# A change to a kernel

A Trainium2 kernel in raw Bass. Each change is traced through the code before it is run; then its result is given, and at the end why.

## The inputs

From the reference program:

~~~python
kernel_name = 'mk_gnn_ffn_d4_gnn_r16_95bd05'
~~~

The reference program's inputs, by name, type and shape:

~~~text
x: float32 [3125, 256]
src: int32 [50000]
dst: int32 [50000]
edge_attr_256: float32 [50000, 256]
L0_gnn_W_lin: float32 [256, 256]
L0_gnn_b_lin: float32 [256]
L0_gnn_W_gat: float32 [256, 256]
L0_gnn_attn_l: float32 [8, 32]
L0_gnn_attn_r: float32 [8, 32]
L0_gnn_gat_bias: float32 [256]
L0_ffn_router_w: float32 [32, 256]
L0_ffn_router_b: float32 [32]
L0_ffn_W1: float32 [32, 256, 64]
L0_ffn_b1: float32 [32, 64]
L0_ffn_W2: float32 [32, 64, 256]
L0_ffn_b2: float32 [32, 256]
L1_gnn_W1: float32 [256, 256]
L1_gnn_b1: float32 [256]
L1_gnn_W2: float32 [256, 256]
L1_gnn_b2: float32 [256]
L1_gnn_W3: float32 [256, 256]
L1_gnn_b3: float32 [256]
L1_gnn_W4: float32 [8, 256]
L1_gnn_b4: float32 [8]
L1_gnn_W5: float32 [8, 256]
L1_gnn_b5: float32 [8]
L1_ffn_Wr: float32 [256, 8]
L1_ffn_br: float32 [8]
L1_ffn_W1: float32 [8, 256, 512]
L1_ffn_b1: float32 [8, 512]
L1_ffn_W2: float32 [8, 512, 256]
L1_ffn_b2: float32 [8, 256]
L1_ffn_gamma: float32 [256]
L1_ffn_beta: float32 [256]
L2_gnn_W1: float32 [4, 256, 512]
L2_gnn_b1: float32 [4, 512]
L2_gnn_bn1_gamma: float32 [4, 512]
L2_gnn_bn1_beta: float32 [4, 512]
L2_gnn_W2: float32 [4, 512, 256]
L2_gnn_b2: float32 [4, 256]
L2_gnn_bn2_gamma: float32 [4, 256]
L2_gnn_bn2_beta: float32 [4, 256]
L2_ffn_Wg: float32 [256, 8]
L2_ffn_bg: float32 [8]
L2_ffn_bias: float32 [8]
L2_ffn_W1: float32 [8, 256, 512]
L2_ffn_b1: float32 [8, 512]
L2_ffn_W2: float32 [8, 512, 256]
L2_ffn_b2: float32 [8, 256]
L3_gnn_W: float32 [256, 256]
L3_gnn_att_src: float32 [8, 32]
L3_gnn_att_dst: float32 [8, 32]
L3_gnn_bias: float32 [256]
L3_gnn_ln_gamma: float32 [256]
L3_gnn_ln_beta: float32 [256]
L3_ffn_attention_mask: float32 [8, 1, 1, 256]
L3_ffn_wr: float32 [256, 1]
L3_ffn_br: float32 [1]
L3_ffn_w1: float32 [256, 1024]
L3_ffn_b1: float32 [1024]
L3_ffn_w2: float32 [1024, 256]
L3_ffn_b2: float32 [256]
~~~

## The kernel

This version passes the check below. Parts that the changes do not touch are left out, as marked.

~~~python
from contextlib import ExitStack, contextmanager
import numpy as np
import concourse.bass as bass
from concourse import mybir
F32 = mybir.dt.float32
F32R = mybir.dt.float32r
I32 = mybir.dt.int32
U32 = mybir.dt.uint32
BF16 = mybir.dt.bfloat16
U16 = mybir.dt.uint16
U8 = mybir.dt.uint8
ALU = mybir.AluOpType
ACT = mybir.ActivationFunctionType
AX = mybir.AxisListType
ENGINE = mybir.EngineType
N, E, D = 3125, 50000, 256
P = 125
T = N // P
EP = 128
CS = -(-E // EP)
KD = D // 128
# ... lines 22 to 24 left out
RING = 64
LOOPS = CS // RING
S = -(-(CS + T - 1) // QUAD) * QUAD
# ... lines 28 to 31 left out
RUNS = 16
STRIPES = 4
RC = -(-CS // RUNS)
C = RUNS * RC
RUN = RC * EP
EPAD = C * EP
NOWHERE = 8192
BLOCKS = 8
BC = RUN // BLOCKS
PAIR = 2 * P
TH = -(-T // 2)
EH = TH * H
WINDOW = 2 * 128 - H
EDGE_COLS = 512
OWN_COLS = 256
GRP = 5
BODY_TILES = 3
SEAT_BODIES = 19
SEAT_TILES = SEAT_BODIES * BODY_TILES
SEATS = SEAT_TILES * P
UNIT = 5
STRIP = 25
STRIPS = N // STRIP
STRIP_STEPS = 516
STRIP_COLS = (T + 1) * STRIP
STRIP_SLOTS = 16
HOTS = 16
# ... lines 59 to 65 stand in the diff
BIG = 1e30
EPS = 1e-5
IN_PUT, IN_FILL, IN_MAX, IN_EXP, IN_SUM, IN_DIVIDE = 9, 14, 24, 7, 24, 22
# ... lines 69 to 86 left out
    def __init__(self, steps, loads=()):
        self.steps, self.loads, self.out, self.var_ready, self.root_ready = steps, loads, None, None, None
class Steps:
    def __init__(self, eng, sem):
        self.eng, self.sem, self.n, self.i, self.per = eng, sem, 0, None, 0
    def mark(self, ins):
        ins.then_inc(self.sem, 1)
        self.n += 1
        return self.n
    def value(self, n=None):
        n = self.n if n is None else n
        return n if self.i is None else self.i * self.per + n
    def wait(self, n=None):
        self.eng.wait_ge(self.sem, self.value(n))
    def then(self, ins):
        self.mark(ins)
        self.wait()
    @contextmanager
    def loop(self, count, per):
        start = self.n
        with self.eng.Fori(0, count) as i:
            self.i, self.per = i, per
            yield i
            assert self.n - start == per, (self.n - start, per)
        self.i, self.n = None, start + count * per
def at(i, n):
    return bass.ds(i * n, n)
class Stage:
# ... lines 115 to 122 left out
    def sb(self, name, shape, dt=F32):
        return self.ctx.enter_context(self.nc.sbuf_tensor(f"{self.name}_{name}", shape, dt))
    def ps(self, name, shape, dt=F32):
        return self.ctx.enter_context(self.nc.psum_tensor(f"{self.name}_{name}", shape, dt))
    def sem(self, name):
        number = self.g.first_sem + len(self.taken)
        self.taken.append(number)
        return self.ctx.enter_context(self.nc.semaphore(f"{self.name}_{name}", number))
    def sems(self, name, n):
        return [self.sem(f"{name}{i}") for i in range(n)]
    def gathers(self, n, count, first=0):
        numbers = range(first, first + n)
# ... lines 135 to 138 left out
    def dram(self, name, shape, dt=F32):
        return self.nc.dram_tensor(f"{self.name}_{name}", shape, dt, kind="Internal").ap()
# ... lines 141 to 183 left out
    return nc.s_assert_within(value, low, high, skip_runtime_bounds_check_because="the tables are clamped where they are made")
WIDE = 112
def in_two(eng, to, of, sem):
    for rows in (slice(0, WIDE), slice(WIDE, P)):
# ... lines 188 to 196 left out
def spread(ap, p=P):
    n = ap.shape[0]
    return bass.AP(ap.tensor, ap.offset, [[0, p], [1, n]])
def prepare(nc, g, A):
    with Stage(nc, g, "prep") as st:
        PS = S // 4
        thr = st.sb("thr", [T, 1])
        first_i = st.sb("first_i", [1, CS], I32)
        first = st.sb("first", [1, CS])
        ones = st.sb("ones", [T, 128])
# ... lines 207 to 218 left out
        base = st.sb("base", [PS, 4])
# ... lines 220 to 233 left out
        zeros = st.sb("zeros", [EP, C * H])
# ... lines 235 to 239 left out
        pid, window, head, head_f, pid_f, src_i, src_f, high, low_part, high_part, w1, w4 = prep_lookup(nc, g, st, A)
# ... lines 241 to 244 left out
        tabs_out, words_known, made = st.sem("tabs_out"), st.sem("words_known"), st.sem("made")
        spread_first, summed, dv, steps_known = st.sem("spread_first"), st.sem("summed"), st.sem("dv"), st.sem("steps_known")
        node_in, node_set, chunks_known, last_in, zeroed = st.gathers(GRP, T // GRP, 8)[0], st.sem("node_set"), st.sem("chunks_known"), st.sem("last_in"), st.sem("zeroed")
        end_ready, end_turned = st.sem("end_ready"), st.sem("end_turned")
        first_ready, past_ready, rows_ready, turned, wset = st.sem("first_ready"), st.sem("past_ready"), st.sem("rows_ready"), st.sem("turned"), st.sem("wset")
# ... lines 250 to 440 left out
        dv, var_ready, sd_ready = st.sem("dv"), st.sem("var_ready"), st.sem("sd_ready")
# ... lines 442 to 463 left out
                act.wait_ge(var_ready, 1)
                act.activation(sd[:], var[:], ACT.Sqrt, bias=eps[:]).then_inc(sd_ready, 1)
def gin(nc, g, A):
# ... lines 467 to 481 stand in the diff
            with st.block() as block:
                @block.vector
                def _(v):
                    x = g.x[:].rearrange("p t d -> p (t d)")
                    lows = low[:].rearrange("p t d -> p (t d)")
# ... lines 487 to 500 left out
                def _(act):
                    highs = high[:].rearrange("p t d -> p (t d)")
                    with act.Fori(0, T // GRP) as i:
                        for j in range(GRP):
                            act.wait_ge(normed, i * GRP + (j + 1))
                            act.activation(highs[:, at(i * GRP + j, D)], full[:, j, :], ACT.Copy).then_inc(rounded, 1)
                @block.sync
# ... lines 508 to 515 stand in the diff
                z1 = st.sb("z1", [128, F1, N])
                scale = st.sb("scale", [128, F1 + KD])
                shift = st.sb("shift", [128, F1 + KD])
                bias, gamma, beta = (cols[:, layer % 2, n, :] for n in range(3))
# ... lines 520 to 522 left out
class Many:
    def __init__(self, st):
        self.key_of = st.sb("key_of", [128, 128])
        self.node1 = st.sb("node1", [P, T])
        self.rest = st.sb("rest", [128, T, PC], F32R)
        self.keys = st.dram("keys", (P, T))
# ... lines 529 to 578 stand in the diff
    q.then(v.max(s.best[:, 8:16], s.key_left))
    q.mark(v.tensor_copy(s.slots[:, 0:16], s.best[:]))
    q.then(v.tensor_copy(s.slots[:, SLOTS:SLOTS + 16], s.best[:]))
    v.sem_inc(s.slots_ready, 1)
    v.wait_ge(s.slots_out, 1)
    q.mark(v.tensor_copy(many.key_of[:], s.spread[:, 0:128]))
    q.then(v.tensor_scalar(s.node[:], s.turned[:, 0:1], -1.0, 0.0, ALU.add, ALU.max))
    q.then(v.tensor_scalar(s.tile_i[:], s.node[:], 1.0 / P, None, ALU.mult))
    q.then(v.tensor_copy(s.tile_f[:], s.tile_i[:]))
    q.then(v.scalar_tensor_tensor(s.in_tile[:], s.tile_f[:], -float(P), s.node[:], ALU.mult, ALU.add))
# ... lines 589 to 597 stand in the diff
        cols = slice(i * GRP * PC, (i + 1) * GRP * PC)
        v.wait_ge(s.counts_in[i], s.counts_before[i] + 16 * GRP)
        if i != GRP - 1:
            v.wait_ge(rest_ready, i + 1)
        q.then(v.tensor_scalar(s.top, s.counts[:, cols].bitcast(I32), KEEP_TOP, None, ALU.bitwise_and))
        v.tensor_tensor(rest[:, cols], s.counts[:, cols], s.top.bitcast(F32), ALU.subtract).then_inc(rest_ready, 1)
    v.wait_ge(rest_ready, GRP)
    v.sem_inc(rest_ready, 1)
PARTS = ((0, 3), (3, 2))
W = 3 * P
UNITS = T // GRP * len(PARTS)
def nodes(i, h, offset=0):
    t0, n = PARTS[h]
    return bass.ds(i * (GRP * P) + (t0 * P + offset), n * P)
def for_parts_ahead(eng, ahead, behind):
    last = T // GRP - 1
    ahead(0, 0)
    with eng.Fori(0, last) as i:
        ahead(i, 1)
        behind(i, 0)
        ahead(i + 1, 0)
        behind(i, 1)
    ahead(last, 1)
    behind(last, 0)
    behind(last, 1)
def norm_affine(v, q, stat, mv, sd, scale, shift, gamma, beta, var_ready, sd_ready):
# ... lines 624 to 627 left out
    v.tensor_copy(sd[:], mv[:, :, 1]).then_inc(var_ready, 1)
    v.wait_ge(sd_ready, 1)
    q.then(v.reciprocal(scale, sd[:]))
# ... lines 631 to 672 stand in the diff
                def _(pool):
                    many_gathers(pool, s, adj, many)
            @block.vector
            def _(v):
                q = Steps(v, dv)
                q.then(v.memset(eps[:], EPS))
# ... lines 679 to 768 stand in the diff
    with Stage(nc, g, f"gin_down{layer}") as st:
        eps = st.sb("eps", [128, 1])
        stat = st.sb("stat", [128, KD, UNITS * 6])
        mv = st.sb("mv", [128, KD, 2])
        sd = st.sb("sd", [128, KD])
        zp = [[st.ps(f"zp{h}{d}", [128, 512]) for d in range(KD)] for h in range(2)]
        hid_ready, z_done, z_out = (st.sem(n) for n in ("hid_ready", "z_done", "z_out"))
        stats, dv, var_ready, sd_ready, w_in = (st.sem(n) for n in ("stats", "dv", "var_ready", "sd_ready", "w_in"))
        z1f, statf = z1[:].rearrange("p f n -> p (f n)"), stat[:].rearrange("p f c -> p (f c)")
        with st.block() as block:
# ... lines 779 to 784 left out
            def _(act):
                with act.Fori(0, T // GRP) as i:
                    for h in range(len(PARTS)):
                        for f in range(F1):
                            part = z1f[:, nodes(i, h, f * N)]
                            act.activation(part, part, ACT.Relu, scale=scale[:, f:f + 1], bias=shift[:, f:f + 1]).then_inc(hid_ready, 1)
# ... lines 791 to 818 left out
def gin_back(nc, g, last, layer, F1, z2, scale, shift, high, low):
    with Stage(nc, g, f"gin_back{layer}") as st:
        hid = st.sb("hid", [128, 2, KD, W])
        tp = [st.ps(f"tp{j}", [P, 512]) for j in range(GRP)]
        hid_ready, turned, put, rounded = (st.sem(n) for n in ("hid_ready", "turned", "put", "rounded"))
        z2f = z2[:].rearrange("p f n -> p (f n)")
        highs, lows = (a[:].rearrange("p t d -> p (t d)") for a in (high, low))
        with st.block() as block:
            @block.scalar
            def _(act):
                def norm(i, h):
                    t0, n = PARTS[h]
# ... lines 831 to 912 left out
def edge_logits(nc, g, name, el, logit, table, ring, ahead, extra=None):
    UNITS_ALL, AHEAD, LEAD, PICKS, GROUP, LOWS, HIGHS, FETCHES = BLOCKS * RUNS, 6, 4, 8, STRIPES, 8, 5, ahead.plan.in_logits
# ... lines 915 to 919 left out
        rest = st.sb("rest", [P, 2, 2, EH])
        pick = st.sb("pick", [EH, PICKS, BC])
        found = [st.ps(f"found{j}", [EH, 512]) for j in range(AHEAD)]
        joined = [st.ps(f"joined{j}", [128, 512]) for j in range(2)]
        hot_ready, looked_up, picked, added, put, mixed, extra_in = (
            st.sem(n) for n in ("hot_ready", "looked_up", "picked", "added", "put", "mixed", "extra_in"))
        lows_in, highs_in = st.sems("lows_in", LOWS), st.sems("highs_in", HIGHS)
        split, dv = st.sem("split"), st.sem("dv")
        ring.rows_in, ring.before = ring_gathers(st, ahead.plan)
# ... lines 929 to 1029 left out
def segment_scans(nc, g, name, values, op, out_f, out_b, ahead=None, fetches=0):
    inner, outer, empty = (ALU.add, ALU.max, -BIG) if op == "max" else (ALU.mult, ALU.add, 0.0)
    with Stage(nc, g, name) as st:
        gates = st.sb("gates", [128, 2])
        rows = st.sb("rows", [1, 4, 128])
# ... lines 1035 to 1039 left out
        dv, ends, turned, carried, spread_out = (st.sem(n) for n in ("dv", "ends", "turned", "carried", "spread_out"))
        first = st.sb("first", [128, RUN]) if out_b is None else None
# ... lines 1042 to 1100 left out
def edge_weights(nc, g, name, logit, weight, ahead, slope=None, mean=None, top=False):
# ... lines 1102 to 1106 left out
                dv, before_exp, exps = st.sem("dv"), st.sem("before_exp"), st.sem("exps")
# ... lines 1108 to 1146 left out
            turned, put, dv = st.sem("turned"), st.sem("put"), st.sem("dv")
# ... lines 1148 to 1169 left out
def sum_heads(nc, g, name, ring, weight, acc, ahead, edge=None, reload=None):
    WH = weight.shape[2]
    HELD, LAST, PLACES = 3, RUN - LOOPS * EDGE_COLS, RUNS // STRIPES
    PARTS = PLACES * EDGE_COLS // OWN_COLS
# ... lines 1174 to 1180 left out
        rows, loaded = ring.rows, st.sems("loaded", len(ahead.plan.places))
# ... lines 1182 to 1184 left out
        zeros = st.sb("zeros", [P, D + WH])
        part = st.ps("part", [128, SETS, 512])
        numbers = st.ps("numbers", [EP, 512])
        IN_PSUM, scales_in = 512 // WH, st.sem("scales_in")
        scales = st.ps("scales", [EP, 512])[:].rearrange("p (c w) -> p c w", w=WH)
        hot_ready, msg_ready, summed, empty, copied, cleared, back_in = (
            st.sem(n) for n in ("hot_ready", "msg_ready", "summed", "empty", "copied", "cleared", "back_in"))
# ... lines 1192 to 1310 left out
        kept = st.sem("kept")
        (sent,), (before,) = st.gathers(1, T)
# ... lines 1313 to 1376 left out
                def multiply(bank, turned_tiles, weights, ready, taken, done):
                    def stage(i, j):
                        pe.wait_ge(ready, i * GRP + j + 1)
                        pe.wait_ge(taken, i * GRP + max(j - 1, 0))
                        for k in range(KD):
                            mm = pe.matmul(bank[j % 2][:, 0:D], turned_tiles[:, j, k, :], weights[:, k, :], start=(k == 0), stop=(k == KD - 1))
                        mm.then_inc(done, 1)
                    return stage
# ... lines 1385 to 1422 left out
        ahead = Ahead(g, st0, "gat", table, PLAN)
# ... lines 1424 to 1429 left out
        ring = Ring(nc, g, st0, "ring", D + H)
# ... lines 1431 to 1466 left out
        ring = Ring(nc, g, st0, "ring", D + 2 * H)
# ... lines 1468 to 1521 left out
        c_in, dv = st.sem("c_in"), st.sem("dv")
# ... lines 1523 to 1543 left out
        rows, loaded = ring.rows, st.sems("loaded", len(ahead.plan.places))
# ... lines 1545 to 1548 left out
        zeros = st.sb("zeros", [P, D + 1])
        part = st.ps("part", [128, SETS, 512])
        numbers, numbered = st.ps("numbers", [EP, 512]), st.sem("numbered")
        hot_ready, mixed, summed, empty, copied = (st.sem(n) for n in ("hot_ready", "mixed", "summed", "empty", "copied"))
        chunk_of, chunks_in_place = st.sb("chunk_of", [1, S], I32), st.sem("chunks_in_place")
        own_in = st.sems("own_in", RING // 2 // QUAD)
        cleared = st.sem("cleared")
# ... lines 1556 to 1613 left out
        ring = Ring(nc, g, st0, "ring", D + 1)
        ahead = Ahead(g, st0, "edge", table, EDGE_PLAN)
# ... lines 1616 to 1638 left out
        rows = st.sb("rows", [P, T, D])
# ... lines 1640 to 1644 left out
        w_in, made, proj_done, proj_ready, dv, normed, x_turned, x_t_ready, kept, e_done, e_out, out = (
            st.sem(n) for n in ("w_in", "made", "proj_done", "proj_ready", "dv", "normed", "x_turned", "x_t_ready", "kept", "e_done", "e_out", "out"))
        (sent,), (before,) = st.gathers(1, T)
# ... lines 1648 to 1683 left out
                def put(i, j):
                    v.wait_ge(e_done, i * GRP + j + 1 + GRP)
                    v.tensor_copy(ends[:, bass.ds(i * GRP + j, 1), :].rearrange("p t h -> p (t h)"), ep[j % 2][:, 0:2 * H]).then_inc(e_out, 1)
# ... lines 1687 to 1715 left out
                def multiply(i, j):
                    pe.wait_ge(x_t_ready, i * GRP + j + 1)
                    pe.wait_ge(e_out, i * GRP + max(j - 1, 0))
                    for k in range(KD):
                        pe.matmul(ep[j % 2][:, 0:2 * H], x_t[:, j, k, :], proj[:, k, :], start=(k == 0), stop=False)
                    pe.matmul(ep[j % 2][:, 0:2 * H], one_row[:], const[:], start=False, stop=True).then_inc(e_done, 1)
# ... lines 1722 to 1738 left out
        w_in, normed, turned, x_t_ready, done, taken, own_put, alone_put, bent, x_added, dv = (
            st.sem(n) for n in ("w_in", "normed", "turned", "x_t_ready", "done", "taken", "own_put", "alone_put", "bent", "x_added", "dv"))
# ... lines 1741 to 1803 left out
                def multiply(i, j):
                    pe.wait_ge(x_t_ready, i * (2 * GRP) + (2 * j + 2 + 2))
                    pe.wait_ge(taken, i * (2 * GRP) + 2 * max(j - 1, 0))
                    for k in range(KD):
                        pe.matmul(sp_[j % 2][:], x_t[:, j, 0, k, :], w23[:, k, :], start=(k == 0), stop=(k == KD - 1))
                    for k in range(KD):
                        mm = pe.matmul(ap_[j % 2][:, 0:D], x_t[:, j, 1, k, :], w1[:, k, :], start=(k == 0), stop=(k == KD - 1))
                    mm.then_inc(done, 1)
# ... lines 1812 to 1820 left out
        part = st.sb("part", [128, GRP, KD, P])
        tp = [st.ps(f"tp{j}", [128, 512]) for j in range(2)]
        hp = [st.ps(f"hp{j}", [P, 512]) for j in range(2)]
        w_in, normed, turned, part_ready, kept, done, out = (
            st.sem(n) for n in ("w_in", "normed", "turned", "part_ready", "kept", "done", "out"))
# ... lines 1826 to 1841 left out
                def put(i, j):
                    v.wait_ge(done, i * GRP + j + 1 + GRP)
                    v.tensor_tensor(head_out[:, bass.ds(i * GRP + j, 1), :].rearrange("p t h -> p (t h)"), hp[j % 2][:, 0:width], b[:], ALU.add).then_inc(out, 1)
# ... lines 1845 to 1867 left out
                def multiply(i, j):
                    pe.wait_ge(part_ready, i * GRP + j + 1)
                    pe.wait_ge(out, i * GRP + max(j - 1, 0))
                    for k in range(KD):
                        mm = pe.matmul(hp[j % 2][:, 0:width], part[:, j, k, :], w[:, k, :], start=(k == 0), stop=(k == KD - 1))
                    mm.then_inc(done, 1)
# ... lines 1874 to 1884 left out
        hid_done, hid_ready, taken, put, dv = (st.sem(n) for n in ("hid_done", "hid_ready", "taken", "put", "dv"))
# ... lines 1886 to 1969 left out
        turn = st.sb("turn", [128, GRP, KD, P])
        tp = [st.ps(f"tp{j}", [128, 512]) for j in range(3)]
        hp = [st.ps(f"hp{j}", [P, 512]) for j in range(3)]
        w_in, normed, turned, turn_ready, kept, done, out = (
            st.sem(n) for n in ("w_in", "normed", "turned", "turn_ready", "kept", "done", "out"))
# ... lines 1975 to 1995 left out
                def put(i, j):
                    v.wait_ge(done, i * GRP + j + 1 + GRP)
                    v.tensor_tensor(logit[:, bass.ds(i * GRP + j, 1), :].rearrange("p t h -> p (t h)"), hp[j % 3][:, 0:width], b[:, 0, :],
                                    ALU.add).then_inc(out, 1)
# ... lines 2000 to 2019 left out
                def multiply(i, j):
                    pe.wait_ge(turn_ready, i * GRP + j + 1 + 2)
                    pe.wait_ge(out, i * GRP + j + 1)
                    for k in range(KD):
                        mm = pe.matmul(hp[j % 3][:, 0:width], turn[:, j, k, :], w[:, k, :], start=(k == 0), stop=(k == KD - 1))
                    mm.then_inc(done, 1)
# ... lines 2026 to 2036 left out
        dv, waited, gap_ready, exp_ready = (st.sem(n) for n in ("dv", "waited", "gap_ready", "exp_ready"))
# ... lines 2038 to 2634 left out
class Ahead:
    HELD = 8
    def __init__(self, g, st, name, table, plan):
        self.g, self.table, self.plan, self.taken, self.put = g, table, plan, 0, 0
        self.held = st.sb(f"{name}_held", [EP, self.HELD, D])
        counts = [len(self.plan.chunks[k::self.HELD]) for k in range(self.HELD)]
# ... lines 2641 to 2677 left out
    def place_free(self, eng, c, summed, known):
        old, q = c - RING, c // QUAD * QUAD
        eng.wait_ge(summed, eng.value_load(self.g.free_at[0:1, old:old + 1], min_val=1 + HOTS, max_val=old + 1 + T + HOTS))
# ... lines 2681 to 2689 left out
                                            in_offset=bass.IndirectOffsetOnAxis(ap=self.g.src_e[:, c:c + 1], axis=0),
                                            ).then_inc(ring.rows_in[c % RING // QUAD], 16)
def gather_first(pool, g, table, ring, c):
# ... lines 2693 to 2699 stand in the diff
        tile_s = st0.sb("tile_s", [EP, STRIP_STEPS], U16)
        numbers = st0.sb("numbers", [EP, STRIP_COLS], U16)
# ... lines 2702 to 2708 stand in the diff
    with Stage(nc, g, "adj_steps") as st:
        first_i = st.sb("first_i", [1, CS], I32)
        first = st.sb("first", [1, CS])
        thr = st.sb("thr", [STRIPS, 1])
        own = st.sb("own", [STRIPS, 1])
        ones = st.sb("ones", [STRIPS, 128])
# ... lines 2715 to 2722 left out
        base = st.sb("base", [PS, J])
# ... lines 2724 to 2741 left out
        firsts_in, made, first_ready, spread_first, past_ready, summed, end_ready, end_turned = (
            st.sem(n) for n in ("firsts_in", "made", "first_ready", "spread_first", "past_ready", "summed", "end_ready", "end_turned"))
        steps_known, tabs_out, tabs_in, rows_ready, turned, put, dv = (
# ... lines 2745 to 2748 left out
        with st.block() as block:
# ... lines 2750 to 2758 left out
            def _(pool):
                pool.iota(thr[:], pattern=[[0, 1]], base=STRIP, channel_multiplier=STRIP,
                          allow_small_or_imprecise_dtypes=True).then_inc(made, 1)
                pool.iota(own[:], pattern=[[0, 1]], base=0, channel_multiplier=1,
                          allow_small_or_imprecise_dtypes=True).then_inc(made, 1)
                pool.memset(ones[:], 1.0).then_inc(made, 1)
                pool.iota(kio[:], pattern=[[1, CS]], base=0, channel_multiplier=0,
                          allow_small_or_imprecise_dtypes=True).then_inc(made, 1)
                pool.iota(sio[:], pattern=[[1, J]], base=0, channel_multiplier=J,
                          allow_small_or_imprecise_dtypes=True).then_inc(made, 1)
                pool.iota(count[:], pattern=[[1, STRIP_COLS]], base=0, channel_multiplier=0,
                          allow_small_or_imprecise_dtypes=True).then_inc(made, 1)
# ... lines 2771 to 2792 left out
            def _(v):
# ... lines 2794 to 2826 left out
                for j in range(J):
                    v.wait_ge(src_in[j], src_before[j] + 16)
                    v.tensor_copy(src_f[:, j, :], src_rows[:, j, :]).then_inc(rows_ready, 1)
# ... lines 2830 to 2841 left out
                q.then(v.tensor_scalar(inside[:], place[:], 0.0, None, ALU.is_ge))
                q.mark(v.scalar_tensor_tensor(inside[:], place[:], float(STRIP), inside[:], ALU.is_lt, ALU.mult))
                q.then(v.scalar_tensor_tensor(far_s[:], hi_s[:], float(STRIP), place[:], ALU.mult, ALU.add))
                q.then(v.scalar_tensor_tensor(below[:], hi_s[:], -float(T + 1), inside[:], ALU.add, ALU.mult))
# ... lines 2846 to 2863 stand in the diff
            with eng.Fori(0, bodies) as i:
                for j in range(0, BODY, QUAD):
                    quad(i, j)
            for j in range(0, STRIP_STEPS - bodies * BODY, QUAD):
                quad(bodies, j)
        with st.block() as block:
            @block.vector
            def _(v):
                v.memset(none[:], 0.0).then_inc(empty, 1)
                v.memset(zeros[:], 0.0).then_inc(empty, 1)
                v.sem_inc(done, STRIP_SLOTS)
                def quad(i, j):
                    s, k = i * BODY + j, j % STRIP_SLOTS
                    v.wait_ge(done, i * BODY + (j + QUAD))
                    v.tensor_tensor(low[:, k:k + QUAD, :], numbers[:, 0:128].unsqueeze(1).to_broadcast([EP, QUAD, 128]),
                                    lo_s[:, bass.ds(s, QUAD)].unsqueeze(2).to_broadcast([EP, QUAD, 128]), ALU.is_equal).then_inc(hot_ready, 1)
                    v.tensor_tensor(far[:, k:k + QUAD, MAIN:], numbers[:, 0:STRIP].unsqueeze(1).to_broadcast([EP, QUAD, STRIP]),
                                    tile_s[:, bass.ds(s, QUAD)].unsqueeze(2).to_broadcast([EP, QUAD, STRIP]), ALU.is_equal).then_inc(hot_ready, 1)
# ... lines 2882 to 2893 stand in the diff
                    pe.wait_ge(hot_ready, i * (BODY // QUAD * (QUAD + 2)) + (j // QUAD + 1) * (QUAD + 2))
                    pe.wait_ge(cleared, (strips[QUAD - 1] & 127) + 1)
# ... lines 2896 to 2902 stand in the diff
            @block.scalar
# ... lines 2904 to 2924 stand in the diff
                    pool.tensor_tensor(own, own, g.ident[0:P, 0:P], ALU.add).then_inc(mixed, 1)
            @block.sync
            def _(sp):
# ... lines 2928 to 2939 stand in the diff
    sp.dma_start(cols[:, layer % 2, :, :], A["L2_gnn_cols"][layer]).then_inc(w_in, 16)
def row_stats(v, q, tools, rows, mean, rstd, turn):
    n = len(rows)
    q.mark(v.memset(tools.small[:, 5, 0:n], 0.0))
# ... lines 2944 to 2956 left out
    v.wait_ge(tools.root_ready, turn)
# ... lines 2958 to 2962 left out
def build(nc, A, out, layers):
    with ExitStack() as ctx:
# ... lines 2965 to 2970 left out
        g.adj_in = [ctx.enter_context(nc.semaphore(f"adj_in{q}", max(nc.free_semaphores))) for q in range(UNITS_HELD)]
        def sb(name, shape, dt=F32):
            return ctx.enter_context(nc.sbuf_tensor(name, shape, dt))
# ... lines 2974 to 3040 left out
~~~

## The check

Each version is built for the chip and then run in the instruction-level simulator with its race detector on. The run must end, and the outputs must be finite and agree with the reference within bounds. A version can fail by a data race, a semaphore race, a deadlock, NaN or inf, wrong values, a read of memory that it has not written, or a refusal by the build. The simulator fills memory that was never written with NaN and refuses most reads of bytes that still belong to an earlier tile. The race detector takes semaphore waits and drains, with what follows from them, as order. Queue order serves between TensorE's matmuls and transposes, except in the row-tile case below; on another engine it does not order a compute instruction's write after an earlier compute instruction's read, whatever the distance. It also counts as data races, when nothing orders them, two engines on one PSUM bank and 32-partition quadrant, reads included; two matmuls from different row tiles of one tiling mode into one bank and quadrant; and two Pool instructions in which different Q7 cores both read or both write the same 16 partitions, the cores being counted from each operand's start partition. A wait on an engine's compute instruction covers its earlier compute instructions. Most reads of SBUF or PSUM bytes last written under another tensor's name are refused, padding included.

## Change 1, to the kernel above

~~~diff
--- before.py
+++ after.py
@@ -59,7 +59,8 @@
 SETS = 4
 UNITS_HELD = T // UNIT
 PC = P + 1
-ADJ_GROUPS = T + 1
+UP_PARTS = ((0, 4), (4, 4), (8, 4), (12, 4), (16, 3), (19, 3), (22, 3))
+UP_SLOTS = 4
 EXACT = 4096
 SLOTS = 64
 KEEP_TOP = -4096
@@ -467,15 +468,15 @@
     L, EMB = A["L2_gnn_W1"].shape[0], A["L2_gnn_W1"].shape[2]
     F1 = EMB // 128
     with Stage(nc, g, "gin") as st0:
-        adj = st0.dram("adj", (T, 128, ADJ_GROUPS * PC))
+        adj = st0.dram("adj", (T, 128, T * PC))
         w1 = st0.sb("w1", [128, KD, EMB])
         w2 = st0.sb("w2", [128, F1, D])
         cols = st0.sb("cols", [128, 2, 3, F1 + KD])
-        adjacency(nc, g, A, adj)
+        many = Many(st0)
+        adjacency(nc, g, A, adj, many)
         high = st0.sb("high", [P, T, D], F32R)
         low = st0.sb("low", [P, T, D], F32R)
-        ring = st0.sb("ring", [128, UNITS_HELD, 3, UNIT * PC])
-        many = Many(st0)
+        ring = st0.sb("ring", [128, UP_SLOTS, 4, UNIT * PC])
         with Stage(nc, g, "gin_in") as st:
             full = st.sb("full", [P, GRP, D])
             normed, rounded, split, w_in = (st.sem(n) for n in ("normed", "rounded", "split", "w_in"))
@@ -508,8 +509,8 @@
                 def _(sp):
                     load_up(sp, A, 0, w1, w_in)
                     load_cols(sp, A, 0, cols, w_in)
-                    for q in range(UNITS_HELD):
-                        load_adjacency(sp, g, adj, ring, 0, 0, q)
+                    for number in range(UP_SLOTS):
+                        load_adjacency(sp, g, adj, ring, number)
                     sp.wait_ge(w_in, 32)
         for layer in range(L):
             with Stage(nc, g, f"gin_mlp{layer}") as st:
@@ -529,50 +530,36 @@
 def find_many(st, g, adj, many, z1, banks):
     s = Core()
     room = z1[:].rearrange("p f n -> p (f n)")
-    s.degrees = room[0:P, 0:T * P].rearrange("p (t c) -> p t c", c=P)
     s.key_row, s.key_left = room[0:1, N:2 * N], room[0:1, 2 * N:3 * N]
     s.counts = room[:, 2 * N:2 * N + T * PC]
+    small = room[:, 4 * N - 4 * P:]
     s.top = room[:, N - GRP * PC:N].bitcast(I32)
-    s.degree = st.sb("degree", [P, T])
-    s.key = st.sb("key", [P, T])
-    s.ones = st.sb("ones", [1, 128])
+    s.ones = small[0:1, 0:128]
     s.best = st.sb("best", [1, 16])
-    s.slots = st.sb("slots", [1, 128])
+    s.slots = small[0:1, 128:256]
     s.node = st.sb("node", [128, 1])
     s.tile_i = st.sb("tile_i", [128, 1], I32)
     s.tile_f = st.sb("tile_f", [128, 1])
     s.in_tile = st.sb("in_tile", [128, 1])
     s.below = st.sb("below", [128, 1])
-    s.steps = st.sb("steps", [128, T])
-    s.rows_f = st.sb("rows_f", [128, T])
-    s.rows = st.sb("row_list", [128, T], I32)
+    s.steps = small[:, 256:281]
+    s.rows_f = small[:, 281:306]
+    s.rows = small[:, 306:331].bitcast(I32)
     s.spread, s.turned = banks
-    s.made, s.degrees_in, s.key_ready, s.key_out, s.key_in, s.slots_ready, s.slots_out, s.rows_ready = (
-        st.sem(n) for n in ("made", "degrees_in", "key_ready", "key_out", "key_in", "slots_ready", "slots_out", "rows_listed"))
+    s.made, s.key_in, s.slots_ready, s.slots_out, s.rows_ready = (st.sem(n) for n in ("made", "key_in", "slots_ready", "slots_out", "rows_listed"))
     s.counts_in, s.counts_before = st.gathers(GRP, GRP)
     return s
-def many_loads(act, s, adj, many):
-    act.dma_start(s.degrees, adj[:, 0:P, T * PC:T * PC + P].rearrange("t p c -> p t c")).then_inc(s.degrees_in, 16)
-    act.wait_ge(s.key_ready, 1)
-    act.dma_start(many.keys, s.key[:]).then_inc(s.key_out, 16)
-    act.wait_ge(s.key_out, 16)
-    act.dma_start(s.key_row, many.keys.rearrange("(o p) t -> o (p t)", o=1)).then_inc(s.key_in, 16)
 def many_gathers(pool, s, adj, many):
-    pool.iota(many.node1[:], pattern=[[P, T]], base=1, channel_multiplier=1, allow_small_or_imprecise_dtypes=True).then_inc(s.made, 1)
-    pool.iota(s.steps[:], pattern=[[128 * ADJ_GROUPS, T]], base=0, channel_multiplier=0, allow_small_or_imprecise_dtypes=True).then_inc(s.made, 1)
-    pool.memset(s.ones[:], 1.0).then_inc(s.made, 1)
-    pool.memset(s.slots[:], 0.0).then_inc(s.made, 1)
+    pool.iota(s.steps, pattern=[[128 * T, T]], base=0, channel_multiplier=0, allow_small_or_imprecise_dtypes=True).then_inc(s.made, 1)
+    pool.memset(s.ones, 1.0).then_inc(s.made, 1)
+    pool.memset(s.slots, 0.0).then_inc(s.made, 1)
     pool.wait_ge(s.rows_ready, 1)
     rows = adj.rearrange("t p (s c) -> (t p s) c", c=PC)
     for t in (*range(T - GRP, T), *range(T - GRP)):
         pool.indirect_dma_start(out=s.counts[:, t * PC:(t + 1) * PC], out_offset=None, in_=rows,
                                 in_offset=bass.IndirectOffsetOnAxis(ap=s.rows[:, t:t + 1].bitcast(U32), axis=0)).then_inc(s.counts_in[t // GRP], 16)
 def many_slots(v, q, s, many):
-    v.wait_ge(s.made, 4)
-    v.wait_ge(s.degrees_in, 16)
-    by_node = s.degrees.rearrange("p t (n h) -> p h (t n)", h=STRIP)
-    q.then(v.tensor_reduce(s.degree[:], by_node, AX.X, ALU.add))
-    v.scalar_tensor_tensor(s.key[:], s.degree[:], float(EXACT), many.node1[:], ALU.is_ge, ALU.mult).then_inc(s.key_ready, 1)
+    v.wait_ge(s.made, 3)
     v.wait_ge(s.key_in, 16)
     q.then(v.max(s.best[:, 0:8], s.key_row))
     q.then(v.match_replace(s.key_left, s.best[:, 0:8], s.key_row, 0.0))
@@ -589,9 +576,9 @@
     q.then(v.tensor_scalar(s.below[:], s.in_tile[:], 0.0, None, ALU.is_lt))
     q.mark(v.tensor_tensor(s.tile_f[:], s.tile_f[:], s.below[:], ALU.subtract))
     q.then(v.scalar_tensor_tensor(s.in_tile[:], s.below[:], float(P), s.in_tile[:], ALU.mult, ALU.add))
-    q.then(v.scalar_tensor_tensor(s.in_tile[:], s.in_tile[:], float(ADJ_GROUPS), s.tile_f[:], ALU.mult, ALU.add))
-    q.then(v.tensor_scalar(s.rows_f[:], s.steps[:], s.in_tile[:, 0:1], None, ALU.add))
-    v.tensor_copy(s.rows[:], s.rows_f[:]).then_inc(s.rows_ready, 1)
+    q.then(v.scalar_tensor_tensor(s.in_tile[:], s.in_tile[:], float(T), s.tile_f[:], ALU.mult, ALU.add))
+    q.then(v.tensor_scalar(s.rows_f, s.steps, s.in_tile[:, 0:1], None, ALU.add))
+    v.tensor_copy(s.rows, s.rows_f).then_inc(s.rows_ready, 1)
 def many_rests(v, q, s, many, rest_ready):
     rest = many.rest[:].rearrange("p t c -> p (t c)")
     for i in (GRP - 1, *range(GRP - 1)):
@@ -631,42 +618,42 @@
     q.then(v.tensor_tensor(scale, scale, gamma, ALU.mult))
     q.then(v.tensor_tensor(shift, mv[:, :, 0], scale, ALU.mult))
     q.then(v.tensor_tensor(shift, beta, shift, ALU.subtract))
+def parts_ahead(ahead, behind):
+    ahead(0)
+    for p in range(1, len(UP_PARTS)):
+        ahead(p)
+        behind(p - 1)
+    behind(len(UP_PARTS) - 1)
 def gin_up(nc, g, A, layer, L, F1, high, low, many, adj, ring, w1, w2, cols, z1, bias, gamma, beta, scale, shift):
-    BODIES = T // GRP
+    ALL = len(UP_PARTS)
+    UNITS_ALL = ALL * UNITS_HELD
+    first = layer * UNITS_ALL
     with Stage(nc, g, f"gin_up{layer}") as st:
         eps = st.sb("eps", [128, 1])
-        turn = st.sb("turn", [128, 2, KD, W])
-        stat = st.sb("stat", [128, F1, UNITS * 6])
+        turn = st.sb("turn", [128, 2, KD, 4 * P])
+        stat = st.sb("stat", [128, F1, ALL * 6])
         mv = st.sb("mv", [128, F1, 2])
         sd = st.sb("sd", [128, F1])
+        chosen = st.sb("chosen", [P, 2, 128], F32R)
+        rows = st.sb("rows", [128, D], F32R)
         sums = [[st.ps(f"sums{h}{k}", [128, 512]) for k in range(KD)] for h in range(2)]
         zp = [st.ps(f"zp{f}", [128, 512]) for f in range(F1)]
         summed, turn_ready, z_done, z_out = (st.sem(n) for n in ("summed", "turn_ready", "z_done", "z_out"))
         stats, dv, var_ready, sd_ready, used, w_in = (st.sem(n) for n in ("stats", "dv", "var_ready", "sd_ready", "used", "w_in"))
-        chosen = st.sb("chosen", [P, 4, 128], F32R)
-        rows = st.sb("rows", [128, D], F32R)
         chosen_ready, rows_summed, rows_rounded, rows_ready, rest_ready = (
             st.sem(n) for n in ("chosen_ready", "rows_summed", "rows_rounded", "rows_ready", "rest_ready"))
         found = zp[0]
         rest = many.rest[:].rearrange("p t c -> p (t c)")
         s = find_many(st, g, adj, many, z1, (zp[1], zp[2])) if layer == 0 else None
-        z1f, statf = z1[:].rearrange("p f n -> p (f n)"), stat[:].rearrange("p f c -> p (f c)")
         with st.block() as block:
             @block.sync
             def _(sp):
-                def load_part(i, h, number):
-                    for q in range(UNITS_HELD):
-                        sp.wait_ge(used, number + (q + 1))
-                        load_adjacency(sp, g, adj, ring, i, h, q)
                 sp.dma_start(w2[:], A["L2_gnn_W2"][layer].rearrange("(f p) n -> p f n", p=128)).then_inc(w_in, 16)
                 if layer < L - 1:
                     load_cols(sp, A, layer + 1, cols, w_in)
-                with sp.Fori(0, BODIES - 1) as i:
-                    load_part(i, 1, i * (2 * UNITS_HELD))
-                    load_part(i + 1, 0, i * (2 * UNITS_HELD) + UNITS_HELD)
-                load_part(BODIES - 1, 1, (BODIES - 1) * 2 * UNITS_HELD)
-                if layer < L - 1:
-                    load_part(0, 0, (BODIES - 1) * 2 * UNITS_HELD + UNITS_HELD)
+                for u in range(UP_SLOTS, UNITS_ALL + (UP_SLOTS if layer < L - 1 else 0)):
+                    sp.wait_ge(used, u - UP_SLOTS + 1)
+                    load_adjacency(sp, g, adj, ring, first + u)
                 sp.wait_ge(w_in, 32 if layer < L - 1 else 16)
             if layer == 0:
                 @block.gpsimd
@@ -679,90 +666,93 @@
                 if layer == 0:
                     many_slots(v, q, s, many)
                 for t in range(T):
-                    if t >= 4:
-                        v.wait_ge(rows_summed, t - 3)
-                    v.tensor_scalar(chosen[:, t % 4, :], many.key_of[0:P, :], many.node1[:, t:t + 1], None, ALU.is_equal).then_inc(chosen_ready, 1)
+                    if t >= 2:
+                        v.wait_ge(rows_summed, t - 1)
+                    v.tensor_scalar(chosen[:, t % 2, :], many.key_of[0:P, :], many.node1[:, t:t + 1], None, ALU.is_equal).then_inc(chosen_ready, 1)
                 v.wait_ge(rows_rounded, 1)
                 v.tensor_tensor(rows[SLOTS:, :], found[SLOTS:, 0:D], rows[SLOTS:, :].bitcast(F32), ALU.subtract).then_inc(rows_ready, 1)
                 if layer == 0:
                     many_rests(v, q, s, many, rest_ready)
-                def take_stats(i, h):
+                for p, (t0, n) in enumerate(UP_PARTS):
                     for f in range(F1):
-                        v.wait_ge(z_out, (i * 2 + h) * F1 + f + 1 + F1)
-                        v.bn_stats(statf[:, bass.ds(i * 12 + (h * 6 + f * UNITS * 6), 6)], z1f[:, nodes(i, h, f * N)]).then_inc(stats, 1)
-                with v.Fori(0, BODIES) as i:
-                    for h in range(2):
-                        take_stats(i, h)
-                v.wait_ge(stats, UNITS * F1)
+                        v.wait_ge(z_out, p * F1 + f + 1 + F1)
+                        v.bn_stats(stat[:, f, p * 6:(p + 1) * 6], z1[:, f, t0 * P:(t0 + n) * P]).then_inc(stats, 1)
+                v.wait_ge(stats, ALL * F1)
                 norm_affine(v, q, stat, mv, sd, scale[:, 0:F1], shift[:, 0:F1], gamma[:, 0:F1], beta[:, 0:F1], var_ready, sd_ready)
             @block.tensor
             def _(pe):
-                def add_neighbours(i, h):
-                    n = PARTS[h][1]
-                    pe.wait_ge(turn_ready, i * (2 * KD) + (h * KD))
+                def add_neighbours(p):
+                    t0, n = UP_PARTS[p]
+                    h = p % 2
+                    if p >= 1:
+                        pe.wait_ge(turn_ready, p * KD)
                     for q in range(UNITS_HELD):
-                        pe.wait_ge(g.adj_in[q], i * (16 * 2) + 16 * (layer * 2 * BODIES + h + 1))
+                        number = first + p * UNITS_HELD + q
+                        slot = number % UP_SLOTS
+                        pe.wait_ge(g.adj_in[slot], 16 * (number // UP_SLOTS + 1))
                         for c in range(UNIT):
                             t = q * UNIT + c
-                            counts = ring[0:P, q, 0:n, c * PC:(c + 1) * PC].bitcast(F32R)
+                            counts = ring[0:P, slot, 0:n, c * PC:(c + 1) * PC].bitcast(F32R)
                             for k in range(KD):
                                 for piece in (high, low):
                                     mm = pe.matmul(sums[h][k][:, 0:n * PC].rearrange("p (t n) -> p t n", n=PC), piece[:, t, k * 128:(k + 1) * 128],
                                                    counts, start=(t == 0 and piece is high), stop=False)
                         mm.then_inc(used, 1)
-                    if isinstance(i, int) and i == h == 0:
+                        if layer == p == 0 and q == UNITS_HELD - 2:
+                            pe.wait_ge(s.slots_ready, 1)
+                            pe.matmul(s.spread[:, 0:128], s.ones, s.slots, start=True, stop=True)
+                            pe.matmul(s.turned[:, 0:1], s.slots, s.ones[:, 0:1], start=True, stop=True).then_inc(s.slots_out, 1)
+                    if p == 0:
                         choose_rows()
                     if layer == 0:
-                        pe.wait_ge(rest_ready, i + 2)
+                        pe.wait_ge(rest_ready, (t0 + n - 1) // GRP + 2)
                     for k in range(KD):
-                        mm = pe.matmul(sums[h][k][:, 0:n * PC], rows[:, k * 128:(k + 1) * 128],
-                                       rest[:, bass.ds(i * (GRP * PC) + PARTS[h][0] * PC, n * PC)], start=False, stop=True)
+                        mm = pe.matmul(sums[h][k][:, 0:n * PC], rows[:, k * 128:(k + 1) * 128], rest[:, t0 * PC:(t0 + n) * PC], start=False, stop=True)
                     mm.then_inc(summed, 1)
                 def choose_rows():
-                    if layer == 0:
-                        pe.wait_ge(s.slots_ready, 1)
-                        pe.matmul(s.spread[:, 0:128], s.ones[:], s.slots[:], start=True, stop=True)
-                        pe.matmul(s.turned[:, 0:1], s.slots[:], s.ones[:, 0:1], start=True, stop=True).then_inc(s.slots_out, 1)
                     for t in range(T):
                         pe.wait_ge(chosen_ready, t + 1)
                         for piece in (high, low):
-                            mm = pe.matmul(found[:, 0:D], chosen[:, t % 4, :], piece[:, t, :], start=(t == 0 and piece is high),
+                            mm = pe.matmul(found[:, 0:D], chosen[:, t % 2, :], piece[:, t, :], start=(t == 0 and piece is high),
                                            stop=(t == T - 1 and piece is low))
                         mm.then_inc(rows_summed, 1)
                     pe.wait_ge(rows_ready, 1)
-                def multiply(i, h):
-                    n = PARTS[h][1]
-                    pe.wait_ge(turn_ready, i * (2 * KD) + (h * KD + 2 * KD))
+                def multiply(p):
+                    n = UP_PARTS[p][1]
+                    h = p % 2
+                    pe.wait_ge(turn_ready, (p + 2) * KD)
                     for f in range(F1):
-                        pe.wait_ge(z_out, (i * 2 + h) * F1 + f + 1)
+                        pe.wait_ge(z_out, p * F1 + f + 1)
                         for k in range(KD):
                             mm = pe.matmul(zp[f][:, 0:n * P], w1[:, k, f * 128:(f + 1) * 128], turn[:, h, k, 0:n * P],
                                            start=(k == 0), stop=(k == KD - 1))
                         mm.then_inc(z_done, 1)
                 pe.sem_inc(z_done, F1)
-                for_parts_ahead(pe, add_neighbours, multiply)
+                parts_ahead(add_neighbours, multiply)
             @block.scalar
             def _(act):
-                def copy_turned(i, h):
-                    n = PARTS[h][1]
-                    act.wait_ge(summed, i * 2 + (h + 1))
-                    act.wait_ge(z_done, (i * 2 + h) * F1)
+                def copy_turned(p):
+                    n = UP_PARTS[p][1]
+                    h = p % 2
+                    act.wait_ge(summed, p + 1)
+                    if p >= 1:
+                        act.wait_ge(z_done, p * F1)
                     for k in range(KD):
                         act.activation(turn[:, h, k, 0:n * P].rearrange("p (t n) -> p t n", n=P),
                                        sums[h][k][:, 0:n * PC].rearrange("p (t n) -> p t n", n=PC)[:, :, 0:P], ACT.Copy).then_inc(turn_ready, 1)
-                def put(i, h):
-                    n = PARTS[h][1]
+                def put(p):
+                    t0, n = UP_PARTS[p]
                     for f in range(F1):
-                        act.wait_ge(z_done, (i * 2 + h) * F1 + (f + 1 + F1))
-                        act.activation(z1f[:, nodes(i, h, f * N)], zp[f][:, 0:n * P], ACT.Identity,
+                        act.wait_ge(z_done, p * F1 + (f + 1 + F1))
+                        act.activation(z1[:, f, t0 * P:(t0 + n) * P], zp[f][:, 0:n * P], ACT.Identity,
                                        bias=bias[:, f:f + 1]).then_inc(z_out, 1)
                 act.sem_inc(turn_ready, KD)
                 act.sem_inc(z_out, F1)
                 if layer == 0:
-                    many_loads(act, s, adj, many)
+                    act.dma_start(s.key_row, many.keys.rearrange("(o p) t -> o (p t)", o=1)).then_inc(s.key_in, 16)
                 act.wait_ge(rows_summed, T)
                 act.activation(rows[:], found[:, 0:D], ACT.Copy).then_inc(rows_rounded, 1)
-                for_parts_ahead(act, copy_turned, put)
+                parts_ahead(copy_turned, put)
                 act.wait_ge(var_ready, 1)
                 act.activation(sd[:], sd[:], ACT.Sqrt, bias=eps[:]).then_inc(sd_ready, 1)
 def gin_down(nc, g, A, layer, L, F1, z1, w1, w2, bias, gamma, beta, scale, shift):
@@ -2693,7 +2683,7 @@
     pool.indirect_dma_start(out=ring.rows[:, c, 0:D], out_offset=None, in_=table,
                             in_offset=bass.IndirectOffsetOnAxis(ap=g.src_e[:, c:c + 1], axis=0),
                             ).then_inc(ring.rows_in[c // QUAD], 16)
-def adjacency(nc, g, A, adj):
+def adjacency(nc, g, A, adj, many):
     with Stage(nc, g, "adj") as st0:
         lo_s = st0.sb("lo_s", [EP, STRIP_STEPS], U16)
         far_s = st0.sb("far_s", [EP, STRIP_STEPS])
@@ -2702,7 +2692,7 @@
         strip_of = st0.sb("strip_of", [1, STRIP_STEPS], I32)
         end_of = st0.sb("end_of", [1, STRIPS], I32)
         adjacency_steps(nc, g, A, lo_s, far_s, tile_s, numbers, strip_of, end_of)
-        adjacency_counts(nc, g, adj, lo_s, far_s, tile_s, numbers, strip_of, end_of)
+        adjacency_counts(nc, g, adj, many, lo_s, far_s, tile_s, numbers, strip_of, end_of)
 def adjacency_steps(nc, g, A, lo_s, far_s, tile_s, numbers, strip_of, end_of):
     J = 6
     PS = STRIP_STEPS // J
@@ -2846,18 +2836,21 @@
                 q.mark(v.tensor_scalar(tile_s[:], below[:], float(T + 1), None, ALU.add))
                 q.then(v.scalar_tensor_tensor(far_s[:], far_s[:], 1.0, inside[:], ALU.add, ALU.mult))
                 q.then(v.tensor_scalar(far_s[:], far_s[:], -1.0, None, ALU.add))
-def adjacency_counts(nc, g, adj, lo_s, far_s, tile_s, numbers, strip_of, end_of):
+def adjacency_counts(nc, g, adj, many, lo_s, far_s, tile_s, numbers, strip_of, end_of):
     HALF, BODY = STRIP_COLS // 2, 16
     PER_TILE, MAIN = P // STRIP, T * STRIP
+    FROM = 512 - HALF
     with Stage(nc, g, "adj_counts") as st:
         low = st.sb("low", [EP, STRIP_SLOTS, 128], BF16)
         far = st.sb("far", [EP, STRIP_SLOTS, STRIP_COLS], BF16)
         none = st.sb("none", [EP, 128 + 512], BF16)
-        tile = st.sb("tile", [128, 2, ADJ_GROUPS * PC])
-        zeros = st.sb("zeros", [128, STRIP_COLS])
-        part = st.ps("part", [128, SETS, 2, 512])
-        empty, hot_ready, done, copied, cleared, mixed, blank = (
-            st.sem(n) for n in ("empty", "hot_ready", "done", "copied", "cleared", "mixed", "blank"))
+        tile = st.sb("tile", [128, 2, T * PC])
+        zeros = st.sb("zeros", [128, MAIN])
+        part = st.ps("part", [128, SETS, 1024])
+        empty, hot_ready, done, copied, cleared, mixed, blank, numbered, dv, key_ready, key_out = (
+            st.sem(n) for n in ("empty", "hot_ready", "done", "copied", "cleared", "mixed", "blank", "numbered", "dv", "key_ready", "key_out"))
+        degree = st.sb("degree", [P, T])
+        key = st.sb("key", [P, T])
         put = st.sems("put", 2)
         def for_steps(eng, quad):
             bodies = STRIP_STEPS // BODY
@@ -2882,12 +2875,17 @@
                     for n in range(QUAD):
                         v.tensor_scalar(far[:, k + n, 0:MAIN], numbers[:, 0:MAIN], far_s[:, bass.ds(s + n, 1)], None, ALU.is_equal).then_inc(hot_ready, 1)
                 for_steps(v, quad)
+                q = Steps(v, dv)
+                v.wait_ge(done, STRIP_STEPS + STRIP_SLOTS)
+                v.wait_ge(numbered, 1)
+                q.then(v.tensor_reduce(degree[:], part[0:P, :, FROM + MAIN:FROM + STRIP_COLS].rearrange("p s h -> p h s"), AX.X, ALU.add))
+                v.scalar_tensor_tensor(key[:], degree[:], float(EXACT), many.node1[:], ALU.is_ge, ALU.mult).then_inc(key_ready, 1)
             @block.tensor
             def _(pe):
                 pe.wait_ge(empty, 1)
                 for n in range(SETS):
                     for b in range(2):
-                        mm = pe.matmul(part[:, n, b, :], none[:, 0:128], none[:, 128:], start=True, stop=True)
+                        mm = pe.matmul(part[:, n, b * 512:(b + 1) * 512], none[:, 0:128], none[:, 128:], start=True, stop=True)
                 mm.then_inc(cleared, SETS)
                 def quad(i, j):
                     strips = load_steps(nc, ENGINE.PE, strip_of, i * BODY + j, QUAD, STRIPS - 1)
@@ -2896,7 +2894,7 @@
                     for n, strip in enumerate(strips):
                         kept, k = strip & (SETS - 1), (j + n) % STRIP_SLOTS
                         for b in range(2):
-                            mm = pe.matmul(part[:, bass.ds(kept, 1), b, 0:HALF].rearrange("p a c -> p (a c)"), low[:, k, :],
+                            mm = pe.matmul(part[:, bass.ds(kept, 1), FROM + b * HALF:FROM + (b + 1) * HALF].rearrange("p a c -> p (a c)"), low[:, k, :],
                                            far[:, k, b * HALF:(b + 1) * HALF], start=False, stop=True, skip_group_check=True)
                         mm.then_inc(done, 1)
                 for_steps(pe, quad)
@@ -2904,21 +2902,21 @@
             def _(act):
                 act.wait_ge(empty, 2)
                 act.wait_ge(blank, 1)
-                nothing = zeros[:].rearrange("p (b c) -> p b c", b=2)
                 for w in range(STRIPS):
                     t, n = w // PER_TILE, w % PER_TILE
                     last = act.value_load(end_of[0:1, w:w + 1], min_val=1, max_val=STRIP_STEPS + STRIP_SLOTS) if w < STRIPS - 1 else STRIP_STEPS + STRIP_SLOTS
                     if n == 0 and t >= 2:
                         act.wait_ge(put[t % 2], 16 * (t // 2))
                     act.wait_ge(done, last)
-                    held = part[:, w % SETS, :, 0:HALF]
-                    to = tile[:, t % 2, :].rearrange("p (b a c) -> p b a c", b=2, c=PC)[:, :, :, n * STRIP:(n + 1) * STRIP]
-                    act.activation(to, held.rearrange("p b (a c) -> p b a c", c=STRIP), ACT.Copy).then_inc(copied, 1)
+                    held = part[:, w % SETS, FROM:FROM + MAIN]
+                    to = tile[:, t % 2, :].rearrange("p (a c) -> p a c", c=PC)[:, :, n * STRIP:(n + 1) * STRIP]
+                    act.activation(to, held.rearrange("p (a c) -> p a c", c=STRIP), ACT.Copy).then_inc(copied, 1)
                     act.wait_ge(copied, w + 1)
-                    act.activation(held, nothing, ACT.Copy).then_inc(cleared, 1)
+                    act.activation(held, zeros[:], ACT.Copy).then_inc(cleared, 1)
             @block.gpsimd
             def _(pool):
                 pool.memset(tile[:], 0.0).then_inc(blank, 1)
+                pool.iota(many.node1[:], pattern=[[P, T]], base=1, channel_multiplier=1, allow_small_or_imprecise_dtypes=True).then_inc(numbered, 1)
                 for t in range(T):
                     pool.wait_ge(copied, PER_TILE * (t + 1))
                     own = tile[0:P, t % 2, t * PC:t * PC + P]
@@ -2928,12 +2926,16 @@
                 for t in range(T):
                     sp.wait_ge(mixed, t + 1)
                     sp.dma_start(adj[t, :, :], tile[:, t % 2, :]).then_inc(put[t % 2], 16)
+                sp.wait_ge(key_ready, 1)
+                sp.dma_start(many.keys, key[:]).then_inc(key_out, 16)
+                sp.wait_ge(key_out, 16)
                 for n in range(2):
                     sp.wait_ge(put[n], 16 * len(range(n, T, 2)))
-def load_adjacency(sp, g, adj, ring, i, h, q):
-    t0, n = PARTS[h]
-    tiles = adj.rearrange("t p c -> p t c")[:, bass.ds(i * GRP + t0, n), q * (UNIT * PC):(q + 1) * (UNIT * PC)]
-    sp.dma_start(ring[:, q, 0:n, :], tiles).then_inc(g.adj_in[q], 16)
+def load_adjacency(sp, g, adj, ring, number):
+    part, q = divmod(number % (len(UP_PARTS) * UNITS_HELD), UNITS_HELD)
+    t0, n = UP_PARTS[part]
+    tiles = adj.rearrange("t p c -> p t c")[:, t0:t0 + n, q * (UNIT * PC):(q + 1) * (UNIT * PC)]
+    sp.dma_start(ring[:, number % UP_SLOTS, 0:n, :], tiles).then_inc(g.adj_in[number % UP_SLOTS], 16)
 def load_up(sp, A, layer, w1, w_in):
     sp.dma_start(w1[:], A["L2_gnn_W1"][layer].rearrange("(k p) n -> p k n", p=128)).then_inc(w_in, 16)
 def load_cols(sp, A, layer, cols, w_in):
~~~

### Trace

1. Hunks in order.
- Constants: `ADJ_GROUPS` gone; `UP_PARTS` (seven parts of 4 or 3 tiles), `UP_SLOTS = 4`.
- `gin`: `adj` rows become `T * PC`; `Many` is allocated before `adjacency`; `ring` is [128, 4, 4, 630].
- `gin_in` sync: four first loads.
- `find_many`: `ones`, `slots`, `steps`, `rows_f`, `rows` move into `small`, a view of `z1`; `many_loads` gone; `made` counts 3.
- `many_slots`: degree code gone, `float(T)`.
- `gin_up`: static parts; `turn` 500 wide, `chosen` 2 slots; ring slot `number % 4`; slot matmuls moved to `q == 3`.
- `adjacency_counts`: `part` is [128, 4, 1024], `FROM`; degree reduced from PSUM on VectorE; ScalarE clears `MAIN` columns only; `node1` iota; key DMA.
- `load_adjacency` by number.

2. Numbers. T = 25, PC = 126, UNITS_HELD = 5, STRIP_COLS = 650, HALF = 325, MAIN = 625, FROM = 187, STRIPS = 125, SETS = 4. Each set is 1024 fp32, two banks: set n owns banks 2n and 2n+1.

3. Matmul outputs in `adjacency_counts`. b = 0 writes columns 187:512, inside bank 2n; b = 1 writes 512:837, inside bank 2n+1. Neither crosses a bank. `held` is 187:812, across both banks; the Trainium skill, Advanced Engine Details and Errata, says trn2 may read several PSUM banks in one instruction; on a write across banks it does not say. Degree columns are 812:837, in bank 2n+1. They are zeroed by the `start=True` matmuls and never cleared afterwards, so they sum over all strips of the set; the reduce over `s` gives `degree[p, t]`. The values are consistent.

4. Is the new VectorE read of PSUM ordered against ScalarE? VectorE:
`v.wait_ge(done, STRIP_STEPS + STRIP_SLOTS)`, `v.wait_ge(numbered, 1)`, then
`v.tensor_reduce(degree[:], part[0:P, :, FROM + MAIN:FROM + STRIP_COLS]...)`.
This reads banks 1, 3, 5, 7 on partitions 0 to 124, all four quadrants. `done` reaches 532 after 16 from `v.sem_inc` and 516 from the matmuls.
ScalarE at w = 124: `last` = 532, `act.wait_ge(done, last)`, then a copy from `part[:, 0, 187:812]` (124 % 4 = 0), which reads banks 0 and 1 on 128 partitions, then `act.activation(held, zeros[:], ACT.Copy)`, which writes them.
Both engines are released by the same value, `done` = 532.

5. Does some wait carry ScalarE's w = 124 work to VectorE? `numbered` comes from the Pool iota placed before the loop over `pool.wait_ge(copied, ...)`, so it carries nothing of ScalarE. `done` comes from TensorE, whose waits are `empty`, `hot_ready` and `pe.wait_ge(cleared, (strips[QUAD - 1] & 127) + 1)`. The largest strip is 124, giving `cleared >= 125`. `cleared` starts at 4, so this covers clears of strips up to 120 only. Strips 121 to 124, all four sets, stay unordered; strip 124 cannot be covered, since its copy waits for the last matmul. In the other direction ScalarE waits on `put`, `done`, `copied`, `empty`, `blank`, none of which follows the reduce (`dv`, `key_ready`). The VectorE block from `for_steps(v, quad)` to the reduce is printed whole and holds no wait on `copied` or `cleared`. Columns 512:812 and 812:837 are disjoint but share bank 1. The Trainium skill, PSUM — Partial Sum Buffer, says two engines on one bank and quadrant collide even at disjoint columns and even read against read. The check counts this as a data race. The conflict is certain on every schedule.

6. Could the build refuse first? PSUM: `part` is 8 banks as before; `gin_up` has 4 + F1 banks as before. With n = 4, `sums` takes 504 columns and `zp` 500, both under 512; `bn_stats` takes 500 elements. SBUF: `ring` grows from 37800 to 40320 bytes, `turn` from 6000 to 8000, `chosen` falls by 1024, several small tiles leave. `Many` (12600 bytes of `rest`) is now live in `adjacency`, where `high`, `low` and `ring` are not yet allocated. The total cannot be formed from the printed lines. The reduce has one PSUM input, fp32, on VectorE; the iota and the key DMA touch SBUF and DRAM only. Four semaphores are added in `adj_counts`; the semaphore total rests on lines left out.

7. Other new accesses in `adj_counts`. `key` reads `node1` after `numbered` and `degree` after `q.then`. The DMA waits `key_ready`, and sync waits `key_out` before the stage ends. Pool `memset(tile)` and `iota(node1)` are neighbours on different tensors and both start at partition 0; the later `own` add starts at partition 0 too, so the cores match. `tile` is 3150 wide, viewed as 25 groups of 126, matching 625 / 25. Closed.

8. Ring. Layer 0: loads 0 to 3 in `gin_in`. Load u = 4 waits `used >= 1` (unit 0 left slot 0); u = 20 waits 17; u = 34 waits 31; prefetch u = 35 to 38 waits 32 to 35, and `used` ends at 35. TensorE at number 4 waits `adj_in[0] >= 32`; load 8 needs `used >= 5`, so only one DMA per slot is in flight. Layer 1: `first` = 35, slot 3, wait 16 × 9 = 144; slot 3 has had numbers 3, 7, …, 35, nine loads. `35 % 35 = 0` loads part 0, q 0. The counts agree.

9. `gin_up` handshakes. `turn_ready` starts at 2 and gains 2 per part. `add_neighbours(p)` waits 2p, meaning copies of parts up to p − 2, the last reader of `sums[h]`. `multiply(p)` waits 2(p + 2), including copy p. `copy_turned(p)` waits `z_done >= p * F1`, multiplies up to p − 2, the last reader of `turn[:, h]`. `chosen` at t = 2 waits `rows_summed >= 1`, tile 0; at t = 24 it waits 23, tile 22. `rest_ready`: part 0 ends at tile 3 and waits 2 (groups 4, 0); part 1 ends at tile 7 and waits 3; part 5 ends at tile 21 and waits 6, which the final `sem_inc` gives. No cycle appears: the slot matmuls at q = 3 need only `made` and `key_in`.

10. `small`. `4 * N - 4 * P` = 12000, which needs F1 = 4; `F1 = EMB // 128` with EMB = 512 gives it. It is nodes 2625 to 3124 of f = 3, and uses 331 columns, nodes 2625 to 2955, tiles 21 to 23. `put(5)` first overwrites it, after `add_neighbours(5)` has waited `rest_ready >= 6`, which follows all `counts_in` waits, hence the gathers that read `s.rows`. `counts` ends at 9400, below 12000. Each view is written under `z1` before its read (`iota`, `memset`, `tensor_scalar`, `tensor_copy`). `s.top` covers nodes 2495 to 3124 of f = 0; `put(4)` reaches node 2374, `put(5)` again follows `rest_ready >= 6`. `counts` at f = 2 is overwritten by `put(p)` only for groups its wait covered: `put(0)` writes columns 0:500 of group 0's 630. Nothing stays open.

11. Weighing. No printed line gives the build a reason to refuse, though space and semaphore totals are unseen. The ring, handshakes and `small` close. The one open fault is step 5: VectorE's reduce and ScalarE's copy and clear of the last strips meet on banks 1, 3, 5, 7 with no wait between them, in `adj_counts`, before any `gin_up` code runs. The forecast is a data race as a PSUM bank conflict.

Verdict before the run: it fails with a data race (chance of passing: 4 in 100).

### Result

The version failed with a data race.

~~~text
PsumBankConflict: PSUM bank conflict (core 0): DVE READ(adj_counts_part) and the earlier Activation READ(adj_counts_part) both use PSUM bank 1, partitions 0-31, and nothing orders them: the earlier instruction is Activation instruction #1208 and engine DVE is only synchronized with Activation instructions through #1201.
Prior Instruction I-43811 : ACT Activation wait:S[adj_counts_done]>=532 out=[dt.float32@adj_counts_tile_set+100:[[6300, 128], [126, 25], [1, 25]]] in=[dt.float32@adj_counts_part_set+187:[[4096, 128], [1, 625]], 0, 1, 0] func=ActivationFunctionType.Copy  update:S[adj_counts_copied]++1
Current Instruction I-41681 : DVE TensorReduce wait:S[adj_counts_numbered]>=1 out=[dt.float32@adj_counts_degree_set:[[25, 125], [1, 25]]] in=[dt.float32@adj_counts_part_set+812:[[4096, 125], [1, 25], [1024, 4]]] op=AluOpType.add axis=AxisListType.X  update:S[adj_counts_dv]++1
~~~

## Trying a fix

Step 5 of the trace found this: DVE's `adj_counts_part` reduce waits only for `done` and `numbered`, while Activation #1208 copies from bank 1 after `done` >= 532. The repair orders the reduce after ScalarE's last clear, `cleared` = SETS + STRIPS = 129; `copied` would omit that clear.

~~~diff
--- before.py
+++ after.py
@@ -2878,4 +2878,5 @@
                 q = Steps(v, dv)
                 v.wait_ge(done, STRIP_STEPS + STRIP_SLOTS)
+                v.wait_ge(cleared, SETS + STRIPS)
                 v.wait_ge(numbered, 1)
                 q.then(v.tensor_reduce(degree[:], part[0:P, :, FROM + MAIN:FROM + STRIP_COLS].rearrange("p s h -> p h s"), AX.X, ALU.add))
~~~

TensorE adds 4 to `cleared` and ScalarE's 125 clears add one each, so 129 is reached exactly after the last clear. That covers every ScalarE read and write of `part`. ScalarE waits on nothing that follows the reduce, so no cycle appears. The degree columns are outside the clears. The remaining risk is a fault in `gin_up`, which the race hid; its printed counts and reused parts of `z1` agree. Chance of passing: 87 in 100.

The patched version passed the check.

The run confirms the order on `part`, and the check finds no second fault behind the race; the patched version was not run on a chip. The patch cures the fault, since `cleared` at 129 puts ScalarE's last copy and clear before the reduce. It gives up only the overlap of the reduce with those last strips, an overlap that was itself the conflict. The kept wait on `done` is now implied, and every part of the change stays.

## Why change 1 failed

The rule stands in the Trainium skill, PSUM — Partial Sum Buffer: two engines on one bank and quadrant collide, read against read and disjoint columns included. Before the change only ScalarE read `part`; the degree columns left through `tile`, and the degrees were reduced later from SBUF.

A chip would likely be harmed (not run): one semaphore value releases both engines, and that page reports error 1004 and wrong data for colliding readers.

The trace in hindsight. Steps 4 and 5 decided it.

Step 3's "on a write across banks it does not say" is to be read with the Trainium skill, SBUF — State Buffer, which measures ScalarE fp32 PSUM writes whose second block lands in the next bank.

The runs show that the build accepted the unseen space and semaphore totals of step 6. Step 5's largest strip rested partly on left-out lines, and the message bears it out: ScalarE issues two activations per strip, so #1201, seven before the copy of strip 124, is the clear of strip 120. The patched version keeps the ring, handshakes and `small`, which supports steps 8 to 10 in the simulator only.

To carry over. When a change lets another engine read or write a PSUM tile, map each engine's accesses to banks and 32-partition quadrants. For each bank and quadrant that two engines share, look for a chain of waits that puts one engine's access after the other's, in either direction. A common wait on the matmuls' semaphore orders neither engine against the other.
